# A change to a kernel

A Trainium2 kernel in raw Bass. Each change is traced through the code before it is run; then its result is given, and at the end why.

## The inputs

The reference program's inputs, by name, type and shape:

~~~text
x: float32 [16, 512, 512]
ctx_768: float32 [16, 120, 384]
g_xattn: float32 [1]
g_ffn: float32 [1]
L0_xattn_Wq: float32 [512, 512]
L0_xattn_bq: float32 [512]
L0_xattn_Wk: float32 [384, 512]
L0_xattn_bk: float32 [512]
L0_xattn_Wv: float32 [384, 512]
L0_xattn_bv: float32 [512]
L0_xattn_Wo: float32 [512, 512]
L0_xattn_bo: float32 [512]
L0_ffn_weight_q: int8 [512, 512]
L0_ffn_weight_scale: float32 [512]
L0_ffn_bias: float32 [512]
~~~

## The kernel

This version passes the check below. Parts that the changes do not touch are left out, as marked.

~~~python
from contextlib import ExitStack
import numpy as np
import concourse.bass as bass
from concourse import mybir
ALU = mybir.AluOpType
ACT = mybir.ActivationFunctionType
AX = mybir.AxisListType
F32 = mybir.dt.float32
F32R = mybir.dt.float32r
BF16 = mybir.dt.bfloat16
I8 = mybir.dt.int8
I32 = mybir.dt.int32
P = 128
HEADS = 16
DH = 32
ROWG = P // DH
BANK = 512
# ... lines 18 to 21 left out
def nth(n, per, k=0):
    return n * per + k + 1
def gated_layer(nc, x, x_t, ctx_t, consts_f32, consts_bf16, consts_pick, g_xattn, g_ffn, wq, bq, wk, bk, wv, bv, wo, bo,
                wq8, w_scale, w_bias, out):
    B, S, D = x.shape
    PAIRS, _, CT, KEYS2 = ctx_t.shape
    KEYS = KEYS2 // 2
    QT = S // P
    DT = D // P
    SCALE = float(DH) ** -0.5
    assert S == BANK and D == BANK and QT == 4 and DT == 4 and HEADS == DT * ROWG and B == 2 * PAIRS and B >= 4
    x_v = x.rearrange("b (t p) d -> b t p d", t=QT)
# ... lines 34 to 39 stand in the diff
        def ps(name, shape, dt=F32):
            return ctx.enter_context(nc.psum_tensor(name, shape, dt))
        def sem(name):
            return ctx.enter_context(nc.semaphore(name))
# ... lines 44 to 50 stand in the diff
        wv_hi, wv_lo = sb("wv_hi", [P, CT, D], F32R), sb("wv_lo", [P, CT, D], F32R)
        w8_b = sb("w8_b", [P, DT, D], BF16)
        bq_c, bk_c, bv_c = sb("bq_c", [P, DT]), sb("bk_c", [P, DT]), sb("bv_c", [P, DT])
# ... lines 54 to 56 left out
        x_in = sb("x_in", [P, 2, D])
        ln_stats, ln_mv = sb("ln_stats", [P, QT, 6]), sb("ln_mv", [P, QT, 2])
        ln_var, ln_rstd = sb("ln_var", [P, QT]), sb("ln_rstd", [P, QT])
        rstd_b = sb("rstd_b", [P, S])
        xt = sb("xt", [P, DT, S])
# ... lines 62 to 75 stand in the diff
        with nc.sbuf_tensor("u_tail", [P, CT, D], F32) as u_tail:
            pass
        o_hi0, o_lo0 = sb("o_hi0", [P, DT - 1, S], F32R), sb("o_lo0", [P, DT - 1, S], F32R)
        with nc.sbuf_tensor("wk_stage", [P, CT, D], F32) as wk_stage:
            pass
        o_hi1, o_lo1 = sb("o_hi1", [P, DT - 1, S], F32R), sb("o_lo1", [P, DT - 1, S], F32R)
        o_hi_end, o_lo_end = sb("o_hi_end", [P, S], F32R), sb("o_lo_end", [P, S], F32R)
# ... lines 83 to 93 left out
        scores = ps("scores", [P, ROWG, BANK])
        pv_ps, sum_ps = ps("pv_ps", [P, BANK]), ps("sum_ps", [P, BANK])
        bank_a, bank_b = ps("bank_a", [P, BANK]), ps("bank_b", [P, BANK])
        ident_landed, picks_landed = sem("ident_landed"), sem("picks_landed")
# ... lines 98 to 107 left out
        ident_ready, q0_scaled = sem("ident_ready"), sem("q0_scaled")
# ... lines 109 to 111 left out
        consts_ready, pick_ready, gates_ready = sem("consts_ready"), sem("pick_ready"), sem("gates_ready")
# ... lines 113 to 119 left out
        x_scaled, xt_hi_done, x_split = sem("x_scaled"), sem("xt_hi_done"), sem("x_split")
# ... lines 121 to 127 stand in the diff
        max_turned, max_copied = sem("max_turned"), sem("max_copied")
        s_done, p_ready, pv_done = sem("s_done"), sem("p_ready"), sem("pv_done")
# ... lines 130 to 145 left out
        block = ctx.enter_context(nc.Block())
        x0_stage = [x_in[:, 0], x_in[:, 1], on[:], u_sb[:]]
        wq_stage, wv_stage, wo_stage = probs, x1[1][:, 0:CT], x1[0]
        mean_of, rstd0, ident_stage = inv_sum[:, 0:P], inv_sum, rstd_b[:, 0:P]
# ... lines 150 to 163 stand in the diff
            return tile[:].rearrange("p c n -> p (c n)")
        LAST = B - 1
        cen_last = [probs[:, t] for t in range(QT)]
# ... lines 167 to 173 stand in the diff
            def load(landed, dst, src):
                sp.dma_start(dst, src).then_inc(landed, 16)
            def rows(w):
                return w.rearrange("(c p) n -> p c n", p=P)
            def load_x(n, t):
                if n == 1 and t >= 2:
                    load(x1st_landed[t - 2], cen[:, t - 2, 0:D], x_v[n, t])
                else:
                    sp.wait_ge(x_stats, nth(0, QT, t) if n == 1 else nth(n, QT, t) - 2)
                    load(x_landed[t % 2], x_in[:, t % 2], x_v[n, t])
            def load_xt(n):
                if n > 0:
                    sp.wait_ge(x_split, nth(n - 1, DT, 3))
                if n == 1:
                    sp.wait_ge(q_done, nth(0, DT, 0))
                load(xt_landed, xt[:], x_t[n])
            def store_rstd(n):
                sp.wait_ge(x_pool, nth(n, 2, 1))
                sp.dma_start(rstd_v[n % 2], ln_rstd[:]).then_inc(rstd_stored, 16)
            def load_rstd(n):
                sp.wait_ge(rstd_stored, 16 * (n - 1))
                sp.wait_ge(x_scaled, nth(n - 2, DT, 3))
                load(rstd_landed, rstd_b[:], rstd_rows[n % 2].partition_broadcast(P))
            def load_residual(n, t):
                if n > 1:
                    sp.wait_ge(out_stored[n % 2][t], 16 * (n // 2))
                if n == 0:
                    sp.wait_ge(wo_lo_done, 2)
                    sp.wait_ge(bv_ready, 1)
                load(r_landed[n % 2][t], x1_of(n)[:, t], x_v[n, t])
            def load_ctx(pair):
                if pair == 1:
                    sp.wait_ge(k_done, nth(0, DT, 3))
# ... lines 207 to 212 stand in the diff
            for c in range(DT):
                load(wq_landed[c], wq_stage[:, c], rows(wq)[:, c])
            load_ctx(0)
            load(wk_landed[0], wk_stage[:, :, 0:D // 2], rows(wk)[:, :, 0:D // 2])
            load(wk_landed[1], wk_stage[:, :, D // 2:D], rows(wk)[:, :, D // 2:D])
            load_xt(0)
            for t in range(QT):
# ... lines 220 to 226 stand in the diff
                load_x(1, t)
            load(wv_landed, wv_stage, rows(wv))
            load(wo_landed, wo_stage[:], rows(wo))
            load(bv_landed, bv_c[:], bv)
            load_xt(1)
            sp.wait_ge(x_stats, nth(0, QT, 3))
            load(rest_landed, u_sb[:].bitcast(I32), rows(wq8))
            load(rest_landed, gbo_r[:], bo.partition_broadcast(P))
# ... lines 235 to 243 stand in the diff
            load_x(3, 1)
            store_rstd(2)
# ... lines 246 to 270 stand in the diff
                load_residual(i, 2)
                if is_batch(f):
# ... lines 273 to 278 stand in the diff
                if is_batch(f):
# ... lines 280 to 286 left out
            for t in range(QT):
                sp.wait_ge(out_stored[0][t], 16 * (B // 2))
                sp.wait_ge(out_stored[1][t], 16 * (B // 2 - (t in ADDED_LAST)))
            sp.wait_ge(last_stored, 16 * len(ADDED_LAST))
        @block.tensor
        def _(pe):
# ... lines 293 to 324 left out
            def project_k(pair, j, bank):
                cols, half = slice(j * P, (j + 1) * P), slice(j % 2 * KEYS2, (j % 2 + 1) * KEYS2)
                pe.wait_ge(ctx_split, pair + 1)
# ... lines 328 to 338 left out
            def scores_by_query(n, j):
                pe.wait_ge(q_ready, nth(n, DT, j))
                pe.wait_ge(k_ready, nth(n // 2, DT, j))
# ... lines 342 to 368 stand in the diff
                if i > 0 or j > 0:
                    pe.wait_ge(o_norm, nth(i, DT, j) - 1)
                for r in range(ROWG):
                    ins = pe.matmul(sum_ps[STRIPS[r], :], ones_f[0:KEYS, :], probs[0:KEYS, r], start=True, stop=True)
                ins.then_inc(sum_done, 1)
                for r in range(ROWG):
# ... lines 375 to 429 left out
            def step(i):
# ... lines 431 to 433 left out
                pair = n // 2
# ... lines 435 to 629 left out
            pe.wait_ge(pick_ready, 1)
# ... lines 631 to 639 left out
        def _(act):
            def load(landed, dst, src):
                act.dma_start(dst, src).then_inc(landed, 16)
            def high_x(n, c):
# ... lines 644 to 648 left out
                act.activation(xt_hi[:, c], xt[:, c], ACT.Copy).then_inc(xt_hi_done, 1)
            def high_wq(c):
                act.wait_ge(wq_centred, c + 1)
                act.activation(wq_hi[:, c], wq_stage[:, c], ACT.Copy).then_inc(wq_hi_done, 1)
            def high_ctx(pair):
                act.wait_ge(ctx_landed, 16 * (pair + 1))
                if pair > 0:
                    act.wait_ge(v_done, nth(2 * pair - 1, 1))
                act.activation(flat(ctx_hi), flat(ctx_sb), ACT.Copy).then_inc(ctx_hi_done, 1)
            def bias_k(pair, j, bank):
                half = 0 if pair == 0 else j % 2
                act.wait_ge(k_done, nth(pair, DT, j if pair == 0 else j // 2 * 2 + 1))
# ... lines 661 to 687 stand in the diff
                    act.wait_ge(pv_done, nth(i, DT, j) - 1)
                act.activation(probs[0:KEYS], scores[0:KEYS], ACT.Exp, scale=SCALE).then_inc(p_ready, 1)
# ... lines 690 to 694 left out
            def invert_sums(i, j):
                act.wait_ge(log_done, nth(i, DT, j))
                act.activation(inv_sum[:], inv_sum[:], ACT.Exp, scale=-1.0).then_inc(inv_ready, 1)
            def high_o(i, j):
# ... lines 699 to 703 left out
                act.activation(o_hi[i % 2][j], on[:], ACT.Copy).then_inc(o_hi_done, 1)
            def centre(m, t):
# ... lines 706 to 708 left out
                act.activation(cen[:, t % 2, 0:D], x1_of(m)[:, t], ACT.Identity, scale=-1.0,
                               bias=x1_mv[:, t, 0:1]).then_inc(cen_ready, 1)
            def quant_round(m, t):
                act.wait_ge(q_steps, nth(m, 2, t // 2))
                act.activation(cen[:, t % 2, 0:D], cen[:, t % 2, 0:D], ACT.Identity, scale=q_rec[:, t:t + 1],
                               bias=magic[:]).then_inc(scaled, 1)
            def integers(m, t):
# ... lines 716 to 718 left out
                act.activation(z_b[t % 2][:], cen[:, t % 2, 0:D], ACT.Copy, bias=-MAGIC).then_inc(z_ready, 1)
            def centre_last(t):
                act.wait_ge(x1_mean, nth(LAST, QT, t))
                act.activation(cen_last[t], x1_of(LAST)[:, t], ACT.Identity, scale=-1.0,
                               bias=x1_mv[:, t, 0:1]).then_inc(cen_ready, 1)
            def round_last(t):
                act.wait_ge(last_steps, nth(t, 2, 1))
                act.activation(cen_last[t], cen_last[t], ACT.Identity, scale=q_rec[:, t:t + 1],
                               bias=magic[:]).then_inc(scaled, 1)
            def integers_last(t):
                act.wait_ge(scaled, nth(LAST, QT, t))
                act.activation(z_last[t], cen_last[t], ACT.Copy, bias=-MAGIC).then_inc(z_ready, 1)
            def copy_zt_own(m, h, bank):
                act.wait_ge(z_turned, nth(m, 2, h))
                act.activation(zt_own, bank[:].bitcast(BF16), ACT.Copy).then_inc(zt_ready, 1)
            def copy_zt_last(t, bank):
                act.wait_ge(last_turned, t + 1)
                act.activation(zt_last[t], bank[:].bitcast(BF16)[:, 0:D], ACT.Copy).then_inc(last_zt, 1)
            def copy_zt(m, h, bank):
# ... lines 738 to 740 left out
                act.activation(zt[:].rearrange("p t c s -> p (t c s)"), bank[:].bitcast(BF16), ACT.Copy).then_inc(zt_ready, 1)
            def step(i):
# ... lines 743 to 745 left out
                pair = n // 2
                exponentials(i, 0)
                if is_batch(e):
# ... lines 749 to 760 stand in the diff
                if values_next and i > 1:
# ... lines 762 to 771 left out
                if i == 0:
                    act.wait_ge(wo_gated, 1)
                    act.activation(flat(wo_hi), flat(wo_stage), ACT.Copy).then_inc(wo_hi_done, 1)
                if is_batch(e):
# ... lines 776 to 782 stand in the diff
                exponentials(i, 2)
# ... lines 784 to 786 left out
                    bias_q(b, 2, bank_a)
# ... lines 788 to 794 stand in the diff
                if i == 0:
                    bias_k(pair, 2, bank_a)
                    bias_k(pair, 3, bank_a)
# ... lines 798 to 801 left out
                exponentials(i, 3)
# ... lines 803 to 809 stand in the diff
                if is_batch(n):
# ... lines 811 to 820 left out
                if is_batch(b):
# ... lines 822 to 827 stand in the diff
                if values_next:
                    copy_v(n, bank_a)
                    if is_batch(n + 1):
                        high_ctx(pair + 1)
# ... lines 832 to 837 stand in the diff
                exponentials(i, 1)
# ... lines 839 to 845 stand in the diff
                log_sums(i, 1)
# ... lines 847 to 853 stand in the diff
                quant_round(m, 1)
# ... lines 855 to 870 left out
            def turns_and_layers():
# ... lines 872 to 887 left out
                copy_zt_last(3, scores[:, 0])
                for k, t in enumerate(ADDED_LAST):
# ... lines 890 to 895 stand in the diff
            for c in range(DT):
# ... lines 897 to 900 left out
            for c in range(DT):
                bias_k(0, c, scores[:, c])
            high_ctx(0)
            for c in range(CT):
                act.activation(wk_hi[:, c], wk_stage[:, c], ACT.Copy).then_inc(wk_hi_done, 1)
            act.wait_ge(rstd_spread, 1)
# ... lines 907 to 918 stand in the diff
            act.activation(gates[:], gates[:], ACT.Tanh).then_inc(gates_ready, 1)
            act.preload_act_table_set("natural_log_exp_and_others")
            bias_q0(2)
            split_high(0, 1)
            bias_q0(3)
            act.wait_ge(rstd_spread, 2)
            act.activation(rstd_b[:].rearrange("q (p t) -> q t p", t=QT), sum_ps[:].rearrange("q (t p) -> q t p", t=QT),
                           ACT.Copy).then_inc(rstd_copied, 1)
# ... lines 927 to 929 left out
            high_x(1, 1)
# ... lines 931 to 936 stand in the diff
                step(i)
            last_step()
            turns_and_layers()
        @block.vector
        def _(dve):
            def x_statistics(n, t):
# ... lines 943 to 948 left out
                else:
                    dve.wait_ge(x_landed[t % 2], 16 if n == 1 else 16 * (2 * (n - 2) + t // 2 + 2))
                    tile = x_in[:, t % 2]
# ... lines 952 to 955 left out
                dve.bn_aggr(ln_mv[:, t], ln_stats[:, t]).then_inc(x_mean, 1)
# ... lines 957 to 963 stand in the diff
            def gate_rows():
                dve.wait_ge(rest_landed, 16 * REST)
                dve.tensor_scalar(gws_r[:], gws_r[:], gates[:, 1:2], -1.0 / Q_MAX, ALU.mult, ALU.mult)
                dve.tensor_scalar(gbias_r[:], gbias_r[:], gates[:, 1:2], None, ALU.mult)
# ... lines 968 to 971 left out
            def low_x(n, c):
                dve.wait_ge(xt_hi_done, nth(n, DT, c))
                dve.tensor_tensor(xt_lo[:, c], xt[:, c], xt_hi[:, c].bitcast(F32), ALU.subtract).then_inc(x_split, 1)
            def low_ctx(pair):
                dve.wait_ge(ctx_hi_done, pair + 1)
                dve.tensor_tensor(flat(ctx_lo), flat(ctx_sb), flat(ctx_hi).bitcast(F32), ALU.subtract).then_inc(ctx_split, 1)
            def maxima(n, j):
                if j == 0 and n > 0:
                    dve.wait_ge(max_split, nth(n - 1, 1))
                dve.wait_ge(a_done, nth(n, DT, j))
                dve.tensor_reduce(row_max[:].rearrange("p (t r) j -> p r t j", r=ROWG)[:, :, :, j],
                                  scores[:, :, 0:QT * KEYS].rearrange("p r (t k) -> p r t k", t=QT),
# ... lines 984 to 997 stand in the diff
                if i > 0 or j > 0:
                    dve.wait_ge(o_split, nth(i, DT, j) - 1)
                dve.tensor_tensor(on[:], pv_ps[:], inv_sum[:], ALU.mult).then_inc(o_norm, 1)
# ... lines 1001 to 1014 left out
            def quant_factors(m, h):
                two = slice(2 * h, 2 * h + 2)
                dve.wait_ge(amax_done, nth(m, QT, 2 * h + 1))
                for t in (2 * h, 2 * h + 1):
                    dve.tensor_scalar(q_unit[:, t:t + 1], q_amax[:, t:t + 1], 1.0 / Q_MAX, 1.0, ALU.mult,
                                      ALU.mult).then_inc(q_units, 1)
                dve.wait_ge(q_units, nth(m, QT, 2 * h + 1))
                dve.reciprocal(q_rec[:, two], q_unit[:, two]).then_inc(q_steps, 1)
            def low_o_last():
                dve.wait_ge(o_hi_done, nth(LAST, DT, DT - 1))
                dve.tensor_tensor(o_lo[LAST % 2][DT - 1], on[:], o_hi[LAST % 2][DT - 1].bitcast(F32),
                                  ALU.subtract).then_inc(o_last_split, 1)
# ... lines 1027 to 1030 left out
            def quant_factors_last(t):
# ... lines 1032 to 1034 left out
                dve.tensor_scalar(xs_last[:, one], q_amax[:, one], x1_rstd[:, one], Q_EPS, ALU.mult, ALU.max).then_inc(last_xs, 1)
# ... lines 1036 to 1038 left out
                dve.tensor_scalar(q_rec[:, one], rec_last[:, one], x1_rstd[:, one], Q_MAX, ALU.mult, ALU.mult).then_inc(last_steps, 1)
            def dequantise_own(m, t, bank):
# ... lines 1041 to 1046 left out
                dve.scalar_tensor_tensor(out=(u_last if m == LAST else u_own)[t], in0=bank[:], scalar=factors[:, t:t + 1], in1=gws_r[:],
                                         op0=ALU.mult, op1=ALU.mult).then_inc(u_ready, 1)
# ... lines 1049 to 1052 left out
            def dequantise(m, t, bank):
# ... lines 1054 to 1057 left out
                dve.scalar_tensor_tensor(out=u_sb[:], in0=bank[:], scalar=q_xs[:, t:t + 1], in1=gws_r[:],
                                         op0=ALU.mult, op1=ALU.mult).then_inc(u_ready, 1)
            def step(i):
                e, m, b, n, f = i - 2, i - 1, i + 1, i + 2, i + 3
                keys_next = is_batch(n) and n % 2 == 0
                pair = n // 2
# ... lines 1064 to 1073 left out
                if is_batch(b):
# ... lines 1075 to 1091 stand in the diff
                if i == 0:
# ... lines 1093 to 1096 left out
                if is_batch(m):
                    residual(m, 1, bank_b)
# ... lines 1099 to 1105 stand in the diff
                    quant_factors(m, 0)
# ... lines 1107 to 1117 left out
                    x1_statistics(m, 2)
# ... lines 1119 to 1125 stand in the diff
                if is_batch(b):
# ... lines 1127 to 1133 stand in the diff
                if is_batch(m):
                    residual(m, 3, bank_b)
                if is_batch(n):
                    low_x(n, 1)
                    low_x(n, 2)
# ... lines 1139 to 1146 stand in the diff
                    dve.tensor_copy(flat(w8_b), w8_stage).then_inc(rows_ready, 1)
# ... lines 1148 to 1165 stand in the diff
                residual(m, 2, bank_a)
# ... lines 1167 to 1206 left out
            dve.memset(mean_of, 1.0 / D).then_inc(consts_ready, 1)
# ... lines 1208 to 1213 stand in the diff
                x_statistics(0, t)
# ... lines 1215 to 1220 left out
            low_ctx(0)
# ... lines 1222 to 1229 stand in the diff
            maxima(0, 3)
            low_max(0)
            low_x(1, 0)
            low_x(1, 1)
            low_x(1, 2)
            low_x(1, 3)
            split_low(0, 1)
# ... lines 1237 to 1242 stand in the diff
            for i in range(0, LAST):
# ... lines 1244 to 1246 left out
        @block.gpsimd
        def _(pool):
            def x_rstds(n):
# ... lines 1250 to 1254 left out
                pool.tensor_scalar(ln_var[:], ln_mv[:, :, 1], LN_EPS, 1.0, ALU.add, ALU.mult).then_inc(x_pool, 1)
                pool.wait_ge(x_pool, nth(n, 2, 0))
                pool.tensor_tensor(ln_rstd[:], ln_var[:], half_neg[:], ALU.pow).then_inc(x_pool, 1)
            def scale_x(n, c):
# ... lines 1259 to 1264 left out
                pool.tensor_tensor(by_tile, by_tile, rstd_b[:].rearrange("q (p t) -> q t p", t=QT),
                                   ALU.mult).then_inc(x_scaled, 1)
            def x1_deviations(m, h):
                two = slice(2 * h, 2 * h + 2)
                pool.wait_ge(x1_mean, nth(m, QT, 2 * h + 1))
                pool.tensor_scalar(x1_var[:, two], x1_mv[:, two, 1], LN_EPS, 1.0, ALU.add, ALU.mult).then_inc(x1_pool, 1)
# ... lines 1271 to 1273 left out
                pool.tensor_tensor(x1_std[:, two], x1_var[:, two], x1_rstd[:, two], ALU.mult).then_inc(x1_pool, 1)
# ... lines 1275 to 1277 left out
                pool.tensor_scalar(cen[:, :, D], x1_std[:, two], Q_EPS, 1.0, ALU.mult, ALU.mult).then_inc(x1_pool, 1)
# ... lines 1279 to 1398 left out
            for c in range(DT):
                pool.wait_ge(wq_hi_done, c + 1)
                pool.tensor_tensor(wq_lo[:, c], wq_stage[:, c], wq_hi[:, c].bitcast(F32), ALU.subtract).then_inc(wq_lo_done, 1)
            x_rstds(0)
            for c in range(CT):
                pool.wait_ge(wk_hi_done, c + 1)
                pool.tensor_tensor(wk_lo[:, c], wk_stage[:, c], wk_hi[:, c].bitcast(F32), ALU.subtract).then_inc(wk_lo_done, 1)
            for c in range(CT):
                pool.wait_ge(wv_hi_done, c + 1)
                pool.tensor_tensor(wv_lo[:, c], wv_stage[:, c], wv_hi[:, c].bitcast(F32), ALU.subtract).then_inc(wv_lo_done, 1)
# ... lines 1409 to 1415 left out
def kernel(x, ctx_768, g_xattn, g_ffn, L0_xattn_Wq, L0_xattn_bq, L0_xattn_Wk, L0_xattn_bk, L0_xattn_Wv, L0_xattn_bv,
# ... lines 1417 to 1420 left out
    def c(a):
        return np.ascontiguousarray(a)
    x, ctx_768 = np.asarray(x), np.asarray(ctx_768)
    B, KEYS, DC = ctx_768.shape
    DT = x.shape[2] // P
    ctx_t = c(ctx_768.reshape(B // 2, 2, KEYS, DC // P, P).transpose(0, 4, 3, 1, 2).reshape(B // 2, P, DC // P, 2 * KEYS))
    x_t = c(x.reshape(B, x.shape[1], DT, P).transpose(0, 3, 2, 1))
    def columns(v):
# ... lines 1429 to 1440 stand in the diff
    gated_layer(nc, **aps)
    r = run_bass_kernel_spmd(nc, [{f"in_{n}": a for n, a in arrays.items()}], core_ids=[0])
    return r.results[0]["out_x"]
~~~

## The check

Each version is built for the chip and then run in the instruction-level simulator with its race detector on. The run must end, and the outputs must be finite and agree with the reference within bounds. A version can fail by a data race, a semaphore race, a deadlock, NaN or inf, wrong values, a read of memory that it has not written, or a refusal by the build. The simulator fills memory that was never written with NaN and refuses most reads of bytes that still belong to an earlier tile.

## Change 1, to the kernel above

~~~diff
--- before.py
+++ after.py
@@ -34,6 +34,8 @@
     out_v = out.rearrange("b (t p) d -> b t p d", t=QT)
     rstd_rows = nc.dram_tensor("rstd_rows", (2, S), F32).ap()
     rstd_v = rstd_rows.rearrange("h (p t) -> h p t", t=QT)
+    q_rows = nc.dram_tensor("q_rows", (DT, 2, P, S), F32).ap()
+    k_rows = nc.dram_tensor("k_rows", (2, 2, DT, P, KEYS2), F32).ap()
     with ExitStack() as ctx:
         def sb(name, shape, dt=F32):
             return ctx.enter_context(nc.sbuf_tensor(name, shape, dt))
@@ -44,7 +46,7 @@
         ident_r = sb("ident_r", [P, P], F32R)
         ident_b = sb("ident_b", [P, P], BF16)
         ones_f = sb("ones_f", [P, DH])
-        picks, pick = sb("picks", [P, DT]), sb("pick", [P, DT], F32R)
+        picks = sb("picks", [P, HEADS])
         wq_hi, wq_lo = sb("wq_hi", [P, DT, D], F32R), sb("wq_lo", [P, DT, D], F32R)
         wo_hi, wo_lo = sb("wo_hi", [P, DT, D], F32R), sb("wo_lo", [P, DT, D], F32R)
         wk_hi, wk_lo = sb("wk_hi", [P, CT, D], F32R), sb("wk_lo", [P, CT, D], F32R)
@@ -62,14 +64,14 @@
         xt_hi, xt_lo = sb("xt_hi", [P, DT, S], F32R), sb("xt_lo", [P, DT, S], F32R)
         ctx_sb = sb("ctx_sb", [P, CT, KEYS2])
         ctx_hi, ctx_lo = sb("ctx_hi", [P, CT, KEYS2], F32R), sb("ctx_lo", [P, CT, KEYS2], F32R)
-        q_sb = sb("q_sb", [P, DT, S])
-        q_hi, q_lo = ([sb(f"q_{part}{i}", [P, S], F32R) for i in range(2)] for part in ("hi", "lo"))
-        k_hi, k_lo = ([sb(f"k_{part}{i}", [P, KEYS], F32R) for i in range(2)] for part in ("hi", "lo"))
+        q_sb = [sb(f"q_sb{i}", [P, S]) for i in range(2)]
+        q_parts, k_parts = sb("q_parts", [P, 2, S], F32R), sb("k_parts", [P, 2, KEYS2], F32R)
+        q_stack = [sb(f"q_stack{i}", [P, ROWG, S], F32R) for i in range(2)]
+        k_stack = sb("k_stack", [P, HEADS, KEYS], F32R)
         k_sb = [sb(f"k_sb{i}", [P, DT, KEYS2]) for i in range(2)]
         v_sb = [sb(f"v_sb{i}", [P, D]) for i in range(3)]
         row_max = sb("row_max", [P, QT * ROWG, DT])
-        max_sp = sb("max_sp", [P, QT * ROWG, DH], F32R)
-        max_t = sb("max_t", [P, S], F32R)
+        max_sp = sb("max_sp", [P, QT, P], F32R)
         probs = sb("probs", [P, ROWG, S])
         inv_sum = sb("inv_sum", [P, S])
         on = sb("on", [P, S])
@@ -121,7 +123,10 @@
         ctx_hi_done, ctx_split = sem("ctx_hi_done"), sem("ctx_split")
         k_done, k_ready = sem("k_done"), sem("k_ready")
         q_done, q_ready = sem("q_done"), sem("q_ready")
-        qk_hi_done, qk_split = sem("qk_hi_done"), sem("qk_split")
+        q_hi_done, q_split, k_hi_done, k_split = sem("q_hi_done"), sem("q_split"), sem("k_hi_done"), sem("k_split")
+        q_stored, q_stacked = sem("q_stored"), [sem(f"q_stacked{i}") for i in range(2)]
+        k_stored, k_stacked = sem("k_stored"), [sem(f"k_stacked{h}") for h in range(2)]
+        max_spread = sem("max_spread")
         v_done, v_ready = sem("v_done"), sem("v_ready")
         a_done, max_done = sem("a_done"), sem("max_done")
         max_hi_done, max_split = sem("max_hi_done"), sem("max_split")
@@ -150,14 +155,23 @@
         w8_stage = u_sb[:].bitcast(I8)
         ADDED_LAST = (1, 2, 3)
         REST = 5
-        PAIR = 2 * DT
+        MAX_HI, MAX_LO = slice(P - 2 * HEADS, P - HEADS), slice(P - HEADS, P)
         STRIPS = [slice(r * DH, (r + 1) * DH) for r in range(ROWG)]
         def is_batch(n):
             return 0 <= n < B
+        def k_of(i):
+            return i // 2 * 2 + 2
         def keys_of(n):
             return slice((n % 2) * KEYS, (n % 2 + 1) * KEYS)
         def key_tiles(n):
             return n // 2, 2 * (n % 2), 2 * (n % 2) + 1
+        def q_of(n, j):
+            return u_tail[:, j - 1] if n == 0 and j >= 2 else q_sb[j % 2][:]
+        def k_parts_of(pair, j):
+            if pair > 0:
+                return k_parts[:]
+            tile = o_lo0[:, j] if j < DT - 1 else o_lo_end[:]
+            return tile[:, 0:2 * KEYS2].rearrange("p (h k) -> p h k", h=2)
         def x1_of(n):
             return x1[n % 2]
         def flat(tile):
@@ -167,7 +181,7 @@
         zt_own = flat(k_sb[1 - LAST // 2 % 2])[:, 0:D].bitcast(BF16)
         z_last = [xt[:, t // 2, (t % 2) * (D // 2):(t % 2 + 1) * (D // 2)].bitcast(BF16) for t in range(QT)]
         zt_last = [xt[:, 2 + t // 2, (t % 2) * (D // 2):(t % 2 + 1) * (D // 2)].bitcast(BF16) for t in range(QT)]
-        u_own = [q_sb[:, t] for t in range(QT)]
+        u_own = [q_sb[0][:], q_sb[1][:], x_in[:, 0], x_in[:, 1]]
         u_last = [u_tail[:, c] for c in range(CT)] + [rstd_b[:]]
         @block.sync
         def _(sp):
@@ -207,6 +221,38 @@
                 if pair > 0:
                     sp.wait_ge(ctx_split, pair)
                 load(ctx_landed, ctx_sb[:], ctx_t[pair])
+            def store_q(n, j):
+                sp.wait_ge(q_split, nth(n, DT, j))
+                if n > 0:
+                    sp.wait_ge(q_stacked[j % 2], 48 * nth(n - 1, 2, j // 2))
+                sp.dma_start(q_rows[j].rearrange("h p s -> p h s"), q_parts[:].bitcast(F32)).then_inc(q_stored, 16)
+            def stack_q(n, j):
+                sp.wait_ge(q_stored, 16 * nth(n, DT, j))
+                if n > 0 or j >= 2:
+                    sp.wait_ge(s_done, nth(n, DT, j) - 2)
+                for block, part in enumerate((0, 1, 0)):
+                    load(q_stacked[j % 2], q_stack[j % 2][STRIPS[block]].bitcast(F32),
+                         q_rows[j, part].rearrange("(r d) s -> d r s", d=DH))
+            def store_k(pair, j):
+                sp.wait_ge(k_split, nth(pair, DT, j))
+                if pair > 1:
+                    sp.wait_ge(k_stacked[j // 2], 48 * (2 * (pair - 1)))
+                sp.dma_start(k_rows[pair % 2, :, j].rearrange("h p k -> p h k"),
+                             k_parts_of(pair, j).bitcast(F32)).then_inc(k_stored, 16)
+            def stack_k(n, h):
+                sp.wait_ge(k_stored, 16 * nth(n // 2, DT, 2 * h + 1))
+                if n > 0:
+                    sp.wait_ge(s_done, nth(n - 1, DT, 2 * h + 1))
+                heads = slice(h * HEADS // 2, (h + 1) * HEADS // 2)
+                for block, part in enumerate((0, 0, 1)):
+                    rows_of = k_rows[n // 2 % 2, part, 2 * h:2 * h + 2].rearrange("j (r d) k -> d (j r) k", d=DH)
+                    load(k_stacked[h], k_stack[STRIPS[block], heads].bitcast(F32), rows_of[:, :, keys_of(n)])
+            def spread_max(n):
+                sp.wait_ge(max_copied, nth(n, 1))
+                if n > 0:
+                    sp.wait_ge(s_done, nth(n - 1, DT, 3))
+                top = q_stack[0][STRIPS[3], 0:1].bitcast(F32)
+                load(max_spread, q_stack[1][STRIPS[3]].bitcast(F32), top.broadcast_to([DH, ROWG, S]))
             def store(n, t):
                 sp.wait_ge(out_ready, nth(n, QT, t))
                 sp.dma_start(out_v[n, t], x1_of(n)[:, t]).then_inc(out_stored[n % 2][t], 16)
@@ -220,7 +266,6 @@
                 load(x0_landed[t], x0_stage[t], x_v[0, t])
             load(bk_landed, bk_c[:], bk)
             load(bq_landed, bq_c[:], bq)
-            load(picks_landed, picks[:], consts_pick)
             load(gates_landed, gates[:, 0:1], g_xattn.partition_broadcast(P))
             load(gates_landed, gates[:, 1:2], g_ffn.partition_broadcast(P))
             for t in range(QT):
@@ -235,9 +280,18 @@
             load(rest_landed, gws_r[:], w_scale.partition_broadcast(P))
             load(rest_landed, gbias_r[:], w_bias.partition_broadcast(P))
             load(rest_landed, ident_b[:], consts_bf16)
+            for j in range(DT):
+                store_k(0, j)
+            store_q(0, 0)
+            stack_k(0, 0)
+            stack_k(0, 1)
+            stack_q(0, 0)
             load_x(2, 0)
             load_x(2, 1)
             load_ctx(1)
+            store_q(0, 1)
+            stack_q(0, 1)
+            store_q(0, 2)
             load_x(2, 2)
             load_x(2, 3)
             load_x(3, 0)
@@ -246,25 +300,44 @@
             load_rstd(2)
             load_xt(2)
             def step(i):
-                e, n, f = i - 2, i + 2, i + 3
+                e, b, n, f = i - 2, i + 1, i + 2, i + 3
+                spread_max(i)
                 if is_batch(e):
                     store(e, 0)
                 if is_batch(f):
                     load_x(f, 2)
+                if i > 0:
+                    store_q(i, 2)
+                stack_q(i, 2)
                 if is_batch(e):
                     store(e, 1)
                 if i > 0:
                     load_residual(i, 0)
+                store_q(i, 3)
                 if is_batch(f):
                     load_x(f, 3)
                 if i > 0:
                     load_residual(i, 1)
+                if is_batch(b):
+                    stack_k(b, 0)
+                stack_q(i, 3)
+                if is_batch(k_of(i)):
+                    store_k(k_of(i) // 2, 2 * (i % 2))
                 if is_batch(e):
                     store(e, 2)
+                if is_batch(b):
+                    store_q(b, 0)
                 if is_batch(f + 1):
                     load_x(f + 1, 0)
+                if is_batch(k_of(i)):
+                    store_k(k_of(i) // 2, 2 * (i % 2) + 1)
+                if is_batch(b):
+                    stack_q(b, 0)
                 if is_batch(e):
                     store(e, 3)
+                if is_batch(b):
+                    stack_k(b, 1)
+                    store_q(b, 1)
                 if i == 0:
                     load_residual(i, 0)
                     load_residual(i, 1)
@@ -273,6 +346,8 @@
                     store_rstd(f)
                 if is_batch(f + 1):
                     load_x(f + 1, 1)
+                if is_batch(b):
+                    stack_q(b, 1)
                 load_residual(i, 3)
                 if is_batch(n) and n % 2 == 0 and n // 2 + 1 < PAIRS:
                     load_ctx(n // 2 + 1)
@@ -342,27 +417,23 @@
                 for t in range(QT):
                     for r in range(ROWG):
                         ins = pe.matmul(scores[:, r, t * KEYS:(t + 1) * KEYS],
-                                        q_sb[STRIPS[r], j, t * P:(t + 1) * P],
+                                        q_of(n, j)[STRIPS[r], t * P:(t + 1) * P],
                                         k_sb[n // 2 % 2][STRIPS[r], j, keys_of(n)], start=True, stop=True)
                 ins.then_inc(a_done, 1)
             def turn_max(n, bank):
                 pe.wait_ge(max_split, nth(n, 1))
                 for t in range(QT):
-                    ins = pe.matmul(bank[:, t * P:(t + 1) * P], max_sp[:, t * ROWG:(t + 1) * ROWG].rearrange("p r c -> p (r c)"),
-                                    ident_r[:], start=True, stop=True)
+                    ins = pe.matmul(bank[:, t * P:(t + 1) * P], max_sp[:, t], ident_r[:], start=True, stop=True)
                 ins.then_inc(max_turned, 1)
             def scores_by_key(i, j):
-                pe.wait_ge(qk_split, nth(i, 2 * DT, 2 * j + 1))
-                q, k = (q_hi[j % 2], q_lo[j % 2]), (k_hi[j % 2], k_lo[j % 2])
-                for p, (a, b) in enumerate(((0, 0), (0, 1), (1, 0))):
-                    for r in range(ROWG):
-                        pe.matmul(scores[0:KEYS, r], k[a][STRIPS[r]], q[b][STRIPS[r]], start=p == 0, stop=False)
+                pe.wait_ge(q_stacked[j % 2], 48 * nth(i, 2, j // 2))
+                pe.wait_ge(k_stacked[j // 2], 48 * nth(i, 1))
                 if j == 0:
                     pe.wait_ge(max_copied, nth(i, 1))
+                if j == 1:
+                    pe.wait_ge(max_spread, 16 * nth(i, 1))
                 for r in range(ROWG):
-                    rows = slice(r * DH, r * DH + PAIR)
-                    ins = pe.matmul(scores[0:KEYS, r], pick[rows, j:j + 1].broadcast_to([PAIR, KEYS]), max_t[rows],
-                                    start=False, stop=True)
+                    ins = pe.matmul(scores[0:KEYS, r], k_stack[:, j * ROWG + r], q_stack[j % 2][:, r], start=True, stop=True)
                 ins.then_inc(s_done, 1)
             def attend(i, j):
                 pe.wait_ge(p_ready, nth(i, DT, j))
@@ -661,27 +732,33 @@
                 act.activation(k_sb[pair % 2][:, j], bank[:, half * KEYS2:(half + 1) * KEYS2], ACT.Identity,
                                bias=bk_c[:, j:j + 1]).then_inc(k_ready, 1)
             def bias_q(n, j, bank):
+                act.wait_ge(q_split, nth(n, DT, j) - 2)
                 act.wait_ge(q_done, nth(n, DT, j))
-                act.activation(q_sb[:, j], bank[:], ACT.Identity, bias=bq_c[:, j:j + 1]).then_inc(q_ready, 1)
+                act.activation(q_of(n, j), bank[:], ACT.Identity, bias=bq_c[:, j:j + 1]).then_inc(q_ready, 1)
             def bias_q0(j):
                 act.wait_ge(q0_scaled, j + 1)
-                act.activation(q_sb[:, j], q_sb[:, j], ACT.Identity, bias=bq_c[:, j:j + 1]).then_inc(q_ready, 1)
-            def split_high(i, j):
-                act.wait_ge(q_ready, nth(i, DT, j))
-                act.wait_ge(k_ready, nth(i // 2, DT, j))
-                if i > 0 or j >= 2:
-                    act.wait_ge(s_done, nth(i, DT, j) - 2)
-                act.activation(q_hi[j % 2][:], q_sb[:, j], ACT.Copy).then_inc(qk_hi_done, 1)
-                act.activation(k_hi[j % 2][:], k_sb[i // 2 % 2][:, j, keys_of(i)], ACT.Copy).then_inc(qk_hi_done, 1)
+                act.activation(q_of(0, j), q_of(0, j), ACT.Identity, bias=bq_c[:, j:j + 1]).then_inc(q_ready, 1)
+            def split_high(n, j):
+                act.wait_ge(q_ready, nth(n, DT, j))
+                if n > 0 or j > 0:
+                    act.wait_ge(q_stored, 16 * (nth(n, DT, j) - 1))
+                act.activation(q_parts[:, 0], q_of(n, j), ACT.Copy).then_inc(q_hi_done, 1)
+            def split_high_k(pair, j):
+                act.wait_ge(k_ready, nth(pair, DT, j))
+                if pair > 0:
+                    act.wait_ge(k_stored, 16 * (nth(pair, DT, j) - 1))
+                act.activation(k_parts_of(pair, j)[:, 0], k_sb[pair % 2][:, j], ACT.Copy).then_inc(k_hi_done, 1)
             def copy_v(n, bank):
                 act.wait_ge(v_done, nth(n, 1))
                 act.activation(v_sb[n % 3][0:KEYS], bank[0:KEYS], ACT.Copy).then_inc(v_ready, 1)
             def high_max(n):
                 act.wait_ge(max_done, nth(n, DT, 3))
-                act.activation(max_sp[:, :, 0:DT], row_max[:], ACT.Copy).then_inc(max_hi_done, 1)
+                act.activation(max_sp[:, :, MAX_HI], row_max[:].rearrange("p (t r) j -> p t (r j)", r=ROWG),
+                               ACT.Copy).then_inc(max_hi_done, 1)
             def copy_max(n, bank):
                 act.wait_ge(max_turned, nth(n, 1))
-                act.activation(max_t[:], bank[:], ACT.Copy).then_inc(max_copied, 1)
+                act.activation(q_stack[0][STRIPS[3]], bank[STRIPS[3]].unsqueeze(1).broadcast_to([DH, ROWG, S]),
+                               ACT.Copy).then_inc(max_copied, 1)
             def exponentials(i, j):
                 act.wait_ge(s_done, nth(i, DT, j))
                 if i > 0 or j > 0:
@@ -749,12 +826,12 @@
                     centre(e, 3)
                 if is_batch(b):
                     bias_q(b, 0, bank_b)
-                split_high(i, 2)
                 log_sums(i, 0)
                 invert_sums(i, 0)
                 if is_batch(e):
                     quant_round(e, 2)
                     quant_round(e, 3)
+                split_high(i, 3)
                 if keys_next:
                     bias_k(pair, 0, bank_b)
                     bias_k(pair, 1, bank_b)
@@ -776,7 +853,10 @@
                     copy_zt(e, 1, bank_a)
                 log_sums(i, 1)
                 invert_sums(i, 1)
-                split_high(i, 3)
+                if is_batch(b):
+                    split_high(b, 0)
+                if is_batch(k_of(i)):
+                    split_high_k(k_of(i) // 2, 2 * (i % 2))
                 if i == 0:
                     copy_v(2, bank_a)
                 high_o(i, 1)
@@ -788,7 +868,9 @@
                 log_sums(i, 2)
                 invert_sums(i, 2)
                 if is_batch(b):
-                    split_high(b, 0)
+                    split_high(b, 1)
+                if is_batch(k_of(i)):
+                    split_high_k(k_of(i) // 2, 2 * (i % 2) + 1)
                 if is_batch(m):
                     quant_round(m, 0)
                     quant_round(m, 1)
@@ -803,7 +885,6 @@
                 if is_batch(m):
                     centre(m, 2)
                 if is_batch(b):
-                    split_high(b, 1)
                     bias_q(b, 3, bank_b)
                 if is_batch(m):
                     copy_zt(m, 0, bank_a)
@@ -822,6 +903,8 @@
                     copy_max(b, sum_ps)
                 if is_batch(n):
                     high_x(n, 3)
+                if is_batch(b):
+                    split_high(b, 2)
                 if keys_next and i > 0:
                     bias_k(pair, 2, bank_a)
                     bias_k(pair, 3, bank_a)
@@ -832,6 +915,7 @@
             def last_step():
                 i, m, e = LAST, LAST - 1, LAST - 2
                 exponentials(i, 0)
+                split_high(i, 3)
                 centre(e, 3)
                 log_sums(i, 0)
                 invert_sums(i, 0)
@@ -839,7 +923,6 @@
                 quant_round(e, 2)
                 quant_round(e, 3)
                 high_o(i, 0)
-                split_high(i, 2)
                 integers(e, 2)
                 integers(e, 3)
                 centre(m, 0)
@@ -847,7 +930,6 @@
                 invert_sums(i, 1)
                 exponentials(i, 2)
                 copy_zt(e, 1, bank_b)
-                split_high(i, 3)
                 centre(m, 1)
                 high_o(i, 1)
                 quant_round(m, 0)
@@ -890,6 +972,7 @@
                     act.wait_ge(last_out, k + 1)
                     act.dma_start(out_v[LAST, t], x1_of(LAST)[:, t]).then_inc(last_stored, 16)
             load(ident_landed, ident_stage, consts_f32)
+            load(picks_landed, picks[:], consts_pick)
             act.preload_act_table_set("natural_log_exp_and_others")
             act.wait_ge(ident_landed, 16)
             act.activation(ident_r[:], ident_stage, ACT.Copy).then_inc(ident_ready, 1)
@@ -907,12 +990,12 @@
             act.activation(rstd0[:], sum_ps[:], ACT.Copy).then_inc(rstd0_copied, 1)
             act.wait_ge(bq_landed, 16)
             bias_q0(0)
-            act.wait_ge(picks_landed, 16)
-            act.activation(pick[:], picks[:], ACT.Copy, scale=-1.0).then_inc(pick_ready, 1)
             act.wait_ge(wv_landed, 16)
             act.activation(wv_hi[:, 0], wv_stage[:, 0], ACT.Copy).then_inc(wv_hi_done, 1)
             bias_q0(1)
             split_high(0, 0)
+            for j in range(DT):
+                split_high_k(0, j)
             for c in range(1, CT):
                 act.activation(wv_hi[:, c], wv_stage[:, c], ACT.Copy).then_inc(wv_hi_done, 1)
             act.wait_ge(gates_landed, 32)
@@ -931,6 +1014,7 @@
             copy_max(0, pv_ps)
             high_x(1, 2)
             copy_v(1, bank_b)
+            split_high(0, 2)
             high_x(1, 3)
             high_ctx(1)
             for i in range(0, LAST):
@@ -957,7 +1041,7 @@
             def scale_q0(j, bank):
                 dve.wait_ge(rstd0_copied, 1)
                 dve.wait_ge(q_done, nth(0, DT, j))
-                dve.tensor_tensor(q_sb[:, j], bank[:], rstd0[:], ALU.mult).then_inc(q0_scaled, 1)
+                dve.tensor_tensor(q_of(0, j), bank[:], rstd0[:], ALU.mult).then_inc(q0_scaled, 1)
             def centre_wq(c):
                 dve.wait_ge(wq_mean, 1)
                 dve.tensor_tensor(wq_stage[:, c], wq_stage[:, c], pv_ps[:], ALU.subtract).then_inc(wq_centred, 1)
@@ -984,14 +1068,16 @@
                                   AX.X, ALU.max).then_inc(max_done, 1)
             def low_max(n):
                 dve.wait_ge(max_hi_done, nth(n, 1))
-                dve.tensor_tensor(max_sp[:, :, DT:PAIR], row_max[:], max_sp[:, :, 0:DT].bitcast(F32),
-                                  ALU.subtract).then_inc(max_split, 1)
-            def split_low(i, j):
-                dve.wait_ge(qk_hi_done, nth(i, 2 * DT, 2 * j))
-                dve.tensor_tensor(q_lo[j % 2][:], q_sb[:, j], q_hi[j % 2][:].bitcast(F32), ALU.subtract).then_inc(qk_split, 1)
-                dve.wait_ge(qk_hi_done, nth(i, 2 * DT, 2 * j + 1))
-                dve.tensor_tensor(k_lo[j % 2][:], k_sb[i // 2 % 2][:, j, keys_of(i)], k_hi[j % 2][:].bitcast(F32),
-                                  ALU.subtract).then_inc(qk_split, 1)
+                dve.tensor_tensor(max_sp[:, :, MAX_LO], row_max[:].rearrange("p (t r) j -> p t (r j)", r=ROWG),
+                                  max_sp[:, :, MAX_HI].bitcast(F32), ALU.subtract).then_inc(max_split, 1)
+            def split_low(n, j):
+                dve.wait_ge(q_hi_done, nth(n, DT, j))
+                dve.tensor_tensor(q_parts[:, 1], q_of(n, j), q_parts[:, 0].bitcast(F32), ALU.subtract).then_inc(q_split, 1)
+            def split_low_k(pair, j):
+                dve.wait_ge(k_hi_done, nth(pair, DT, j))
+                parts = k_parts_of(pair, j)
+                dve.tensor_tensor(parts[:, 1], k_sb[pair % 2][:, j], parts[:, 0].bitcast(F32),
+                                  ALU.subtract).then_inc(k_split, 1)
             def normalise_o(i, j):
                 dve.wait_ge(inv_ready, nth(i, DT, j))
                 dve.wait_ge(pv_done, nth(i, DT, j))
@@ -1075,17 +1161,17 @@
                     maxima(b, 0)
                 normalise_o(i, 0)
                 if i == 0:
-                    split_low(i, 2)
+                    split_low(i, 3)
                     x_statistics(2, 2)
                     x_statistics(2, 3)
                 if is_batch(m):
                     residual(m, 0, bank_a)
                 if is_batch(m):
                     x1_statistics(m, 0)
+                if i > 0:
+                    split_low(i, 3)
                 if i > 0 and is_batch(f):
                     x_statistics(f, 1)
-                if i > 0:
-                    split_low(i, 2)
                 if is_batch(b):
                     maxima(b, 1)
                 normalise_o(i, 1)
@@ -1099,7 +1185,10 @@
                     x1_statistics(m, 1)
                 if i > 0 and is_batch(f):
                     x_statistics(f, 2)
-                split_low(i, 3)
+                if is_batch(b):
+                    split_low(b, 0)
+                if is_batch(k_of(i)):
+                    split_low_k(k_of(i) // 2, 2 * (i % 2))
                 if is_batch(m):
                     quant_max(m, 0)
                     quant_max(m, 1)
@@ -1119,7 +1208,10 @@
                 if is_batch(f):
                     x_statistics(f, 3)
                 if is_batch(b):
-                    split_low(b, 0)
+                    split_low(b, 1)
+                if is_batch(k_of(i)):
+                    split_low_k(k_of(i) // 2, 2 * (i % 2) + 1)
+                if is_batch(b):
                     maxima(b, 3)
                 if is_batch(m):
                     dequantise(m, 0, bank_a)
@@ -1127,7 +1219,6 @@
                     low_max(b)
                 normalise_o(i, 3)
                 if i == 0:
-                    split_low(b, 1)
                     fold_rows(bank_b)
                 if is_batch(n):
                     low_x(n, 0)
@@ -1139,8 +1230,8 @@
                     low_x(n, 3)
                 if is_batch(m):
                     x1_statistics(m, 3)
-                if i > 0:
-                    split_low(b, 1)
+                if is_batch(b):
+                    split_low(b, 2)
                 if i == LAST - 1:
                     dequantise(m, 1, bank_a)
                 if i == 0:
@@ -1148,18 +1239,17 @@
                     dve.wait_ge(rows_ready, 1)
             def last_step():
                 i, m, e = LAST, LAST - 1, LAST - 2
+                split_low(i, 3)
                 quant_max(e, 2)
                 quant_max(e, 3)
                 quant_factors(e, 1)
                 normalise_o(i, 0)
                 residual(m, 0, bank_b)
                 x1_statistics(m, 0)
-                split_low(i, 2)
                 residual(m, 1, bank_a)
                 x1_statistics(m, 1)
                 normalise_o(i, 1)
                 quant_max(m, 0)
-                split_low(i, 3)
                 dequantise(e, 2, bank_b)
                 quant_max(m, 1)
                 quant_factors(m, 0)
@@ -1208,6 +1298,9 @@
             dve.memset(ones_f[:], 1.0).then_inc(consts_ready, 1)
             dve.memset(max_sp[:].bitcast(F32), 0.0).then_inc(consts_ready, 1)
             dve.memset(magic[:], MAGIC).then_inc(consts_ready, 1)
+            dve.wait_ge(picks_landed, 16)
+            dve.tensor_scalar(k_stack[STRIPS[3]], picks[STRIPS[3]].unsqueeze(2).broadcast_to([DH, HEADS, KEYS]), -1.0, None,
+                              ALU.mult).then_inc(pick_ready, 1)
             for c in range(DT):
                 centre_wq(c)
             for t in range(QT):
@@ -1222,8 +1315,10 @@
             maxima(0, 0)
             x_statistics(1, 2)
             scale_q0(2, bank_a)
+            split_low(0, 0)
+            for j in range(DT):
+                split_low_k(0, j)
             maxima(0, 1)
-            split_low(0, 0)
             x_statistics(1, 3)
             scale_q0(3, bank_b)
             maxima(0, 2)
@@ -1237,6 +1332,7 @@
             low_ctx(1)
             x_statistics(2, 0)
             x_statistics(2, 1)
+            split_low(0, 2)
             dve.wait_ge(gates_ready, 1)
             dve.wait_ge(wo_landed, 16)
             dve.tensor_scalar(flat(wo_stage), flat(wo_stage), gates[:, 0:1], None, ALU.mult).then_inc(wo_gated, 1)
@@ -1429,12 +1525,12 @@
         return c(np.asarray(v).reshape(-1, P).T)
     arrays = dict(
         x=c(x), x_t=x_t, ctx_t=ctx_t, consts_f32=np.eye(P, dtype=np.float32), consts_bf16=np.eye(P, dtype=ml_dtypes.bfloat16),
-        consts_pick=np.tile(np.eye(DT, dtype=np.float32), (P // DT, 1)),
+        consts_pick=c(np.tile(np.eye(P // 8).reshape(ROWG, DT, ROWG, DT).transpose(0, 1, 3, 2).reshape(P // 8, P // 8), (8, 1)).astype(np.float32)),
         g_xattn=c(g_xattn), g_ffn=c(g_ffn), wq=c(L0_xattn_Wq), bq=columns(L0_xattn_bq), wk=c(L0_xattn_Wk),
         bk=columns(L0_xattn_bk), wv=c(L0_xattn_Wv), bv=columns(L0_xattn_bv), wo=c(L0_xattn_Wo), bo=c(L0_xattn_bo),
         wq8=c(np.asarray(L0_ffn_weight_q).T).view(np.int32),
         w_scale=c(L0_ffn_weight_scale), w_bias=c(L0_ffn_bias))
-    nc = bacc.Bacc("TRN2", target_bir_lowering=False, num_devices=1)
+    nc = bacc.Bacc("TRN2", target_bir_lowering=False, num_devices=1, dynamic_dma_scratch_size=1024)
     aps = {n: nc.dram_tensor(f"in_{n}", a.shape, mybir.dt.from_np(a.dtype), kind="ExternalInput").ap()
            for n, a in arrays.items()}
     aps["out"] = nc.dram_tensor("out_x", x.shape, F32, kind="ExternalOutput").ap()
~~~

### Trace

1. The diff in order.
   - DRAM scratch `q_rows` and `k_rows`. `picks` widened to [P, 16].
   - `q_sb` becomes two tiles. New `q_parts`, `k_parts`, `q_stack`, `k_stack`. `max_sp` reshaped, `max_t` gone.
   - Semaphores `q_hi_done`, `q_split`, `k_hi_done`, `k_split`, `q_stored`, `q_stacked[2]`, `k_stored`, `k_stacked[2]`, `max_spread`.
   - Helpers `k_of`, `q_of`, `k_parts_of`. `u_own` moves to `q_sb` and `x_in`.
   - SP gains `store_q`, `stack_q`, `store_k`, `stack_k`, `spread_max`, in prologue and step.
   - PE: scores become one 128-row matmul per head row.
   - ACT and DVE: new splits, `copy_max` into strip 3, pick setup moved to DVE.
   - Host: new `consts_pick`, smaller DMA scratch.

2. Is the stacked product right? `stack_q` uses parts (0, 1, 0), `stack_k` uses (0, 0, 1). Strips give hi·hi, lo(q)·hi(k), hi(q)·lo(k), the three old terms. In `rows_of`, j steps 128·KEYS2 and r steps 32·KEYS2, so `(j r)` merges and head index j*4+r matches `k_stack[:, j * ROWG + r]`.

3. Does strip 3 subtract the right maximum? `max_sp` columns 96+4r+j hold hi and 112+4r+j hold lo. After the turn these are rows 96.. and 112... The host matrix after its transpose has row 4r+j and column 4j'+r', one where equal, tiled eight times; rows 96 and 112 both start a tile. DVE multiplies by -1.0. Values agree. DVE is the writer of `k_stack` strip 3 and raises `pick_ready`, which PE awaits at 1.

4. Is strip 3 of the q stacks reused safely? `copy_max(b)` writes `q_stack[0]` on ACT after `exponentials(i, 2)`, which waited on s_done (i,2), its last reader. `spread_max(n)` waits `max_copied` n+1 and s_done (n-1,3). PE waits `max_spread` 16(n+1) before j=1, so s_done (i,2) also implies that the spread has read its source. Start partition 96 is legal. Closed.

5. Are `q_parts` and `q_rows` reused safely? `split_high(n, j)` waits `q_stored` 16·(4n+j), meaning all earlier stores. For (0,1) that is 16, (1,2) 96, (3,3) 240. The next store needs this split, so at most one q store is in flight and each count is unambiguous. `store_q(n, j)` waits `q_stacked[j % 2]` at 48·(2(n-1)+j//2+1), which includes (n-1, j). `stack_q` waits s_done 4n+j-1, the reader two back on that slot. The three loads of a stack are awaited together, at a multiple of 48.

6. Do the aliases collide? With CT=3 (384 columns), `u_tail` is 6144 bytes, like `o_hi0`. `q_of(0,2)` and `q_of(0,3)` lie in `u_tail[:, 1]` and `[:, 2]`, i.e. `o_hi0`; pair 0 `k_parts` lie in `o_lo0` and `o_lo_end`. They are disjoint. `high_o(0, 1)` follows `split_low(0, 2)`, and `high_o(0, 2)` needs `normalise_o(0, 2)`, later than `split_low(0, 3)` on DVE.

7. Can the prologue on SP lock up? `load_x(3, 1)` needs x_stats (2,3), which DVE does in step 0 after `maxima(1, 0)`, `normalise_o(0, 0)` and `split_low(0, 3)`. The last needs `store_q(0, 2)`, issued earlier on SP. `spread_max(0)` sits behind these; PE needs it only at scores (0,1). The PE order against scores by query of batch 1 is left out, so no cycle is shown. In step i, `split_high(i, 3)` needs `store_q(i, 2)`, near the top of SP's step; `split_high(b, 1)` needs `store_q(b, 0)`, which precedes the waits on s_done (i,3). No cycle is visible.

8. Space: removed are 4096 net of `q_sb`, 8192 of q parts, 2048 of `max_t`; added are 4096 and 16384, plus key terms of 64·KEYS net. Growth is 6144+64·KEYS, about 10 to 14 KiB for KEYS of 64 to 128, against 15 KiB released by the scratch argument if the default is the 16 KiB of the Trainium skill's SBUF page. The total cannot be formed.

9. Do the k stores have the same single-flight property? For pair > 0, `split_high_k` waits `k_stored` at 16·(4·pair+j), so yes: pair 1, j=0 waits 64, j=1 waits 80. For pair 0 that wait is skipped by `if pair > 0:`, and `k_parts_of(0, j)` gives four separate tiles. SP runs `for j in range(DT): store_k(0, j)`, each waiting only `k_split` j+1, and `if pair > 1` skips the other wait. Four DMAs, each `.then_inc(k_stored, 16)`, may all be in flight: 64 increments outstanding.

10. What does the first consumer wait for? `stack_k(0, 0)` waits `k_stored` 16·nth(0,4,1) = 32, then reads `k_rows[0, part, 0:2]`, written by stores 0 and 1. Could the stores' issue order make 32 mean those two? The Trainium skill's DMA page says that the 16 engines finish independently, that completion is not FIFO per issuing engine, and that two DMAs in flight sharing a semaphore let a later one's increments fill an earlier count. For instance 12+12 from stores 0 and 1 plus 8 from store 2 gives 32 with bytes missing.

11. Does anything else order them? Between the stores and the wait there are only `store_q(0, 0)` and its `q_split` wait, which concerns DVE, not the stores' completion. `split_high(0, 1)` awaits `q_stored`, a different semaphore. `stack_k(0, 1)` awaits 64, all four, but is issued after `stack_k(0, 0)` has passed. Nothing closes the first wait. The printed older loads that may be in flight together use a semaphore each (`wq_landed[c]`, `wk_landed[0]` and `[1]`, `x0_landed[t]`), or one total, as `rest_landed` with 16·REST; the wait at 32 of 64 is new in kind.

12. Weighing: arithmetic, strips, q staging and aliases hold. The wait on `k_stored` at 32 can be met by different increments among four stores in flight, on every schedule in which they overlap, and it stands before the first scores. The dependent read of `k_rows` is unordered as a consequence, but the ambiguous wait comes first. The forecast is a semaphore race; the remaining chance lies with a detector that takes one queue's DMAs as ordered.

Verdict before the run: it fails with a semaphore race (chance of passing: 30 in 100).

### Result

The version failed with a semaphore race.

~~~text
SemaphoreRace: SP (I-97) waits for semaphore $184 k_stored >= 32, which can be met by SP (I-87) (incremented it to 16), SP (I-89) (incremented it to 32) and also by SP (I-91) (incremented it to 48), SP (I-93) (incremented it to 64): on hardware the wait may pass after either.
~~~

## Trying a fix

Steps 9 to 11 found it: I-97 is the wait of `stack_k(0, 0)` at 32, I-87 and I-89 are stores 0 and 1, I-91 and I-93 stores 2 and 3. `stack_k(1, 0)` repeats that count; the patch raises both to 64.

~~~diff
--- before.py
+++ after.py
@@ -241,5 +241,5 @@
                              k_parts_of(pair, j).bitcast(F32)).then_inc(k_stored, 16)
             def stack_k(n, h):
-                sp.wait_ge(k_stored, 16 * nth(n // 2, DT, 2 * h + 1))
+                sp.wait_ge(k_stored, 16 * nth(n // 2, DT, 3 if n < 2 else 2 * h + 1))
                 if n > 0:
                     sp.wait_ge(s_done, nth(n - 1, DT, 2 * h + 1))
~~~

At 64 the wait counts all four unordered stores of pair 0. Every later store follows ACT's wait at 64 in `split_high_k(1, 0)`, so it cannot stand in for them. `stack_k(0, 1)` already waited at 64 directly behind, so no deadlock is added, and no space is used. Later pairs store one at a time. The remaining risk is a fault in the left-out PE order or the alias reuse that this stop hid. Chance of passing: 72 in 100.

The patched version deadlocked.

~~~text
DeadlockException: Deadlock detected!
simulate(): machine quiescent with 16 timeline(s) still parked — deadlock:
  Core 0: SP waits for DVE, DVE waits for ACT, ACT waits for SP.
  Core 0: SP is stuck at I-116 (DMACopy, kernel.py:228): q_split (Sem178) is 1 and must be >= 2. DVE I-8981 (TensorTensor, kernel.py:1075) would add 1, but comes 1 instruction after I-8979, where DVE is stuck; 62 more instructions would add to it.
  Core 0: DVE is stuck at I-8979 (TensorTensor, kernel.py:1058): xt_hi_done (Sem169) is 7 and must be >= 8. ACT I-6786 (Activation, kernel.py:720) would add 
~~~

### A second try, on top of the first

The first fault is gone; this deadlock lay behind it. SP I-116 is `store_q(0, 1)`, awaiting `q_split` 2. DVE I-8979 is `low_x(1, 3)`, awaiting `xt_hi_done` 8, with `split_low(0, 1)` behind it. The ACT part is cut; by the code, ACT stands at the added `split_high(0, 2)`, awaiting `q_stored` 32, in front of `high_x(1, 3)`. Swapping these two lines breaks the cycle and keeps DVE's order. SP has a like shape: `spread_max(0)` and `stack_q(0, 2)` stand behind loads that await `x_stats` 11 to 13. Count 11 follows `normalise_o(0, 0)`, 13 likely follows `normalise_o(0, 1)`. If PE issues the next scores before that attention, it closes too, so both staging transfers move ahead.

~~~diff
--- before.py
+++ after.py
@@ -293,4 +293,5 @@
             stack_q(0, 1)
             store_q(0, 2)
+            spread_max(0)
             load_x(2, 2)
             load_x(2, 3)
@@ -302,12 +303,13 @@
             def step(i):
                 e, b, n, f = i - 2, i + 1, i + 2, i + 3
-                spread_max(i)
+                if i > 0:
+                    spread_max(i)
                 if is_batch(e):
                     store(e, 0)
-                if is_batch(f):
-                    load_x(f, 2)
                 if i > 0:
                     store_q(i, 2)
                 stack_q(i, 2)
+                if is_batch(f):
+                    load_x(f, 2)
                 if is_batch(e):
                     store(e, 1)
@@ -1015,6 +1017,6 @@
             high_x(1, 2)
             copy_v(1, bank_b)
+            high_x(1, 3)
             split_high(0, 2)
-            high_x(1, 3)
             high_ctx(1)
             for i in range(0, LAST):
~~~

ACT now raises `xt_hi_done` to 8, so DVE reaches `split_low(0, 1)`, SP stores it and `split_high(0, 2)` passes. `spread_max(0)` needs `copy_max(0, pv_ps)`, which precedes that split on ACT, and its count stays one per batch. `load_x(f, 2)` now follows a wait on the first scores of step i, which do not need it. No space is added. Left-out PE waits and reuse of the `q_sb` tiles may still hide a fault. Chance of passing: 62 in 100.

The patched version passed the check.

The patched version passed (not run on a chip). That confirms the full count of 64 and the swap on ACT, and the patch cures both faults. It orders more than needed: `stack_k(0, 0)` also waits for stores 2 and 3, whose overlap with it is given up, and `load_x(f, 2)` now waits behind `stack_q(i, 2)`. The two moves on SP rest on a guess at PE's left-out order; no run tested them alone.

## Why change 1 failed

For a wait for at least a count, an increment that it does not count and that could stand in for one it counts is safe only if ordered after the wait, or after the increments counted. The tool's message shows the first rule broken; the Trainium skill's DMA page gives the ground: the 16 engines finish independently, so two DMAs in flight on one semaphore can fill an earlier count. Before the change the key parts went from ACT and DVE to PE inside SBUF, with no DMA and no `k_stored`.

A run on a chip could give wrong values: the stack loads may read `k_rows` bytes of store 0 or 1 not yet landed.

The second fault has its own rule. Each engine issues its instructions in program order, so a wait holds back all that stands behind it. A wait must not depend, through other engines, on an instruction placed after it in its own queue.

The trace in hindsight. Steps 9 to 11 decided the first fault, and they hold.

Step 7 is false in "No cycle is visible". Its chain stops at the loop's splits and leaves out `split_high(0, 2)` in ACT's prologue, though the lines that close the cycle are all printed. Step 12's statement that the q staging holds is true of the reuse of its buffers alone, since that deadlock runs through the wait on `q_stored`. The first run did not report it; the second run, with only the `k_stored` wait repaired, ended in that deadlock.

Step 7 rested partly on the left-out PE order, which the runs do not disclose. Step 8 could form no total; the patched version builds with the same buffers.

To carry over. When a change puts several DMAs on one semaphore, check whether a wait asks for less than all that can be in flight. When it adds a DMA round trip between splits, follow the chain over all queues in the prologue as well as in the loop.
